# A change to a kernel

A Trainium2 kernel in raw Bass. Each change is traced through the code before it is run; then its result is given, and at the end why.

## The inputs

From the reference program:

~~~python
kernel_name = 'mk_flamingo_gated_d4_seqx_r8_d158c9'
~~~

The reference program's inputs, by name, type and shape:

~~~text
x: float32 [32, 64, 128]
ctx_1024: float32 [32, 64, 128]
mask_BxSxS2_bf0: bool [32, 64, 64]
mask_BxS2_bf1: bool [32, 64]
g_xattn: float32 [4]
g_ffn: float32 [4]
L0_ffn_gate_w: float32 [16, 128]
L0_ffn_w_gate_up: float32 [16, 128, 128]
L0_ffn_w_down: float32 [16, 64, 128]
L0_ffn_shared_w_gate: float32 [352, 128]
L0_ffn_shared_w_up: float32 [352, 128]
L0_ffn_shared_w_down: float32 [128, 352]
L0_ffn_shared_gate_w: float32 [1, 128]
L1_xattn_wq: float32 [128, 128]
L1_xattn_bq: float32 [128]
L1_xattn_wk: float32 [128, 128]
L1_xattn_bk: float32 [128]
L1_xattn_wv: float32 [128, 128]
L1_xattn_bv: float32 [128]
L1_xattn_wo: float32 [128, 128]
L1_xattn_bo: float32 [128]
L1_ffn_Wr: float32 [128, 8]
L1_ffn_br: float32 [8]
L1_ffn_W1: float32 [8, 128, 512]
L1_ffn_b1: float32 [8, 512]
L1_ffn_g1: float32 [8, 512]
L1_ffn_be1: float32 [8, 512]
L1_ffn_W2: float32 [8, 512, 128]
L1_ffn_b2: float32 [8, 128]
L1_ffn_g2: float32 [8, 128]
L1_ffn_be2: float32 [8, 128]
L2_xattn_W_Q: float32 [128, 128]
L2_xattn_W_K: float32 [128, 128]
L2_xattn_W_V: float32 [128, 128]
L2_xattn_W_O: float32 [128, 128]
L2_ffn_Wg: float32 [4, 128]
L2_ffn_bg: float32 [4]
L2_ffn_Wi: float32 [512, 128]
L2_ffn_Wo: float32 [128, 512]
L2_ffn_A: float32 [4, 4, 128]
L2_ffn_B: float32 [4, 512, 4]
L3_xattn_ln_x_g: float32 [128]
L3_xattn_ln_x_b: float32 [128]
L3_xattn_ln_l_g: float32 [128]
L3_xattn_ln_l_b: float32 [128]
L3_xattn_qn_g: float32 [64]
L3_xattn_kn_g: float32 [64]
L3_xattn_Wq: float32 [128, 1024]
L3_xattn_Wkv: float32 [128, 2048]
L3_xattn_Wout: float32 [1024, 128]
L3_xattn_bout: float32 [128]
L3_ffn_qw: float32 [128, 128]
L3_ffn_qb: float32 [128]
L3_ffn_kw: float32 [128, 32]
L3_ffn_kb: float32 [32]
L3_ffn_vw: float32 [128, 32]
L3_ffn_vb: float32 [32]
L3_ffn_ow: float32 [128, 128]
L3_ffn_ob: float32 [128]
L3_ffn_gate_w: float32 [128, 8]
L3_ffn_w1: float32 [8, 128, 256]
L3_ffn_w2: float32 [8, 256, 128]
L3_ffn_norm1_w: float32 [128]
L3_ffn_norm2_w: float32 [128]
~~~

## The kernel

This version passes the check below. Parts that the changes do not touch are left out, as marked.

~~~python
from contextlib import ExitStack
import concourse.bass as bass
from concourse import mybir
F32 = mybir.dt.float32
I32 = mybir.dt.int32
U32 = mybir.dt.uint32
U8 = mybir.dt.uint8
ALU = mybir.AluOpType
ACT = mybir.ActivationFunctionType
AX = mybir.AxisListType.X
P = 128
BATCH, SEQ, D = 32, 64, 128
TILES = 4
# ... lines 14 to 41 left out
        self.engine, self.sem, self.n = None, sem, 0
    def on(self, engine):
        self.engine = engine
# ... lines 45 to 92 left out
def build(nc, args, out):
    ctx = ExitStack()
    with ctx:
# ... lines 96 to 111 left out
        tg = sb("tg", [P, 8])
# ... lines 113 to 115 left out
        bout3 = sb("bout3", [P, D])
# ... lines 117 to 147 left out
        banks = [ctx.enter_context(nc.psum_tensor(f"bank{i}", [P, 512], F32)) for i in range(8)]
# ... lines 149 to 187 left out
        def layer_norm(dve, link, jobs, by_pool=False, twice=False):
# ... lines 189 to 235 left out
        def rms_last(dve, link):
# ... lines 237 to 247 left out
            link(dve.scalar_tensor_tensor(x[:, :, :], rows, tg[:, 7:8], x[:, :, :], ALU.mult, ALU.add))
# ... lines 249 to 274 left out
        def top_two(dve, link, scores, n, at, with_best=None):
# ... lines 276 to 284 left out
        def one_hots(dve, link, dst, tmp, place, n):
            iota = k_const["iota"][:, 0:n].unsqueeze(1).to_broadcast([P, TILES, n])
            link.last_of([dve.tensor_tensor(dst, iota, place[:, :, 0:1].to_broadcast([P, TILES, n]), ALU.is_equal),
                          dve.tensor_tensor(tmp, iota, place[:, :, 1:2].to_broadcast([P, TILES, n]), ALU.is_equal)])
            link(dve.tensor_tensor(dst, dst, tmp, ALU.add))
        def spread(dve, link, dst, tmp, place, first, second, n):
            iota = k_const["iota"][:, 0:n].unsqueeze(1).to_broadcast([P, TILES, n])
            def wide(a):
                return a.to_broadcast([P, TILES, n])
# ... lines 294 to 298 left out
        class KeysValues:
# ... lines 300 to 323 left out
            def place_values(self, dve, t, bank):
# ... lines 325 to 327 left out
                own = k_const["pmask"].unsqueeze(1).unsqueeze(1).to_broadcast([P, PAIR, HP // 2, 16])
# ... lines 329 to 331 left out
            def key_blocks(self, engine, t):
                engine.tensor_tensor(kx[:, 2 * t:2 * t + 2, :, :],
                                     kT[:, t * P:(t + 1) * P].rearrange("p (b k) -> p b k", k=SEQ)
                                     .unsqueeze(2).to_broadcast([P, PAIR, GROUP, SEQ]),
                                     k_const["hmask"].unsqueeze(1).unsqueeze(3).to_broadcast([P, PAIR, GROUP, SEQ]),
# ... lines 337 to 342 left out
        def attention(prev, turn_no, after, w, kv, kv_waits, q_bias, neg, finish):
# ... lines 344 to 350 left out
            oT = [small[:, 384 + D * i:384 + D * (i + 1)] for i in range(2)]
            row_sum = k_const["row_sum"].rearrange("p (i m) -> p i m", i=2)
            def body(block, q_done, q_ready, scored,
                     s_ready, p_ready, turned, pT_ready, mixed, oT_ready, done, taken):
# ... lines 355 to 359 left out
                def _(pe):
                    def scores(t):
                        if t >= 2:
                            pe.wait_ge(s_ready, 2 * t - 2)
                        if neg is not None:
                            for g in range(HEADS // GROUP):
                                pe.matmul(banks[2 * (t % 2) + g][:, :], ident,
                                          neg[:, t, :].unsqueeze(1).to_broadcast([P, GROUP, SEQ]), start=True, stop=False)
# ... lines 368 to 390 left out
                    def mix(t):
# ... lines 392 to 394 left out
                        if t >= 2:
                            pe.wait_ge(taken, t - 1)
# ... lines 397 to 409 left out
                    def project(t):
                        pe.wait_ge(oT_ready, t + 1)
                        pe.matmul(o_bank(t)[:, 2 * P:2 * P + D], oT[t % 2], w["wo"],
                                  start=True, stop=True).then_inc(done, 1)
# ... lines 414 to 437 left out
                    for step in range(TILES + 3):
                        if 0 <= step - 1 < TILES:
                            turn(step - 1)
                        if 0 <= step - 3 < TILES:
                            project(step - 3)
# ... lines 443 to 478 left out
                def _(dve):
# ... lines 480 to 486 left out
                    def shift(t):
                        dve.wait_ge(scored, t + 1)
                        for half in range(2):
# ... lines 490 to 495 left out
                            ins = dve.tensor_tensor(d, s, mx[:, t, hs].unsqueeze(2).to_broadcast([P, 8, SEQ]),
                                                    ALU.subtract)
                            ins.then_inc(s_ready, 1)
                    def normalise(t):
                        dve.wait_ge(mixed, t + 1)
                        link(dve.reciprocal(rc[t % 2], o_bank(t)[:, P:2 * P]))
                        dve.tensor_tensor(oT[t % 2], o_bank(t)[:, 0:P], rc[t % 2], ALU.mult).then_inc(oT_ready, 1)
                    next_rows = iter(())
                    for step in range(TILES + 3):
# ... lines 505 to 515 left out
                        if 0 <= step - 3 < TILES:
                            dve.wait_ge(done, step - 2)
                            finish(dve, link, step - 3, o_bank(step - 3)[:, 2 * P:2 * P + D]).then_inc(taken, 1)
                        if step in (4, 6):
                            dve.wait_ge(taken, step - 2)
                            next_rows = after(dve, link, (step - 4) // 2)
                            some(next_rows, 2 if after is rms_pair else 3)
                    run(next_rows)
                ends.append(Ends((s_ready, 6), (taken, 4)))
            ends = []
            stage("q_done q_ready scored s_ready p_ready turned pT_ready mixed oT_ready done taken", body)
# ... lines 527 to 546 left out
        def load_block(sp, i):
# ... lines 548 to 555 left out
            sp.dma_start(mask3_words[:, :, :], m3[i:i + 1].to_broadcast([P, TILES * PAIR, SEQ // 4]))\
# ... lines 557 to 592 left out
        def open_rows(dve, link):
# ... lines 594 to 596 left out
            link(dve.scalar_tensor_tensor(part, banks[2][:, :].rearrange("p (t d) -> p t d", t=TILES),
                                          tg[:, 0:1], xn_next[:, :, :], ALU.mult, ALU.mult))
# ... lines 599 to 617 left out
            link(dve.tensor_scalar(any2[:, :], any2[:, :], 0.5 * NEG, tg[:, 2:3], ALU.is_gt, ALU.mult))
# ... lines 619 to 630 left out
        def ffn0(i, prev, turn_no, after):
# ... lines 632 to 644 left out
            def body(block, rest_cleared, routed, halves_ready, sig_ready, comb_ready, up_done, sil_ready, weighted, hid_ready,
                     turned, hidT_ready, down_done, taken):
# ... lines 647 to 649 left out
                def _(pe):
# ... lines 651 to 679 left out
                    def down(s):
                        t, g = steps[s]
                        pe.wait_ge(hidT_ready, s + 1)
                        if g == 0 and t >= 2:
                            pe.wait_ge(taken, t - 1)
# ... lines 685 to 723 left out
                def _(pool):
                    pool.memset(h_shared[:, :, 352:384], 0.0).then_inc(rest_cleared, 1)
                    pool.wait_ge(comb_ready, 1)
                    for s, (t, g) in enumerate(steps):
                        if g < 4:
                            pool.wait_ge(sil_ready, s + 1)
                            q = sil[s % 2][:, 0:256].rearrange("p (e f) -> p e f", e=4)
                            c = comb[:, t, 4 * g:4 * g + 4].unsqueeze(2).to_broadcast([P, 4, 64])
# ... lines 732 to 737 left out
                def _(dve):
# ... lines 739 to 770 left out
                    for s in range(n + 2):
# ... lines 772 to 774 left out
                        if s >= 2 and steps[s - 2][1] == 4:
                            t = steps[s - 2][0]
                            dve.wait_ge(down_done, s - 1)
                            dve.scalar_tensor_tensor(x[:, t, :], banks[6 + t % 2][:, 0:D], tg[:, 4:5], x[:, t, :],
                                                     ALU.mult, ALU.add).then_inc(taken, 1)
                            if t % 2 == 1:
                                dve.wait_ge(taken, t + 1)
                                next_rows = after(dve, link, t // 2)
                    run(next_rows)
                ends.append(Ends((hid_ready, len(steps) - 1), (taken, 4)))
            stage("cleared routed halves sig comb up sil weighted hid turned hidT down taken", body)
            return ends[0]
        def ffn1(prev, turn_no, after):
# ... lines 788 to 804 left out
            def body(block, x_done, routed, half_ready, sig_ready, up_done, hT_ready, squares_summed, squared, down_done,
# ... lines 806 to 916 left out
                def _(dve):
# ... lines 918 to 921 left out
                    link(dve.tensor_tensor(lg, banks[3][:, 0:32].rearrange("p (t e) -> p t e", t=TILES),
                                           k_f1["br"].unsqueeze(1).to_broadcast([P, TILES, 8]), ALU.add))
# ... lines 924 to 999 left out
                    rows = [after(dve, link, pair) for pair in range(2)]
                    for pair in range(2):
                        own = slice(2 * pair, 2 * pair + 2)
                        link(dve.scalar_tensor_tensor(x[:, own, :], total[:, own, :], tg[:, 5:6], x[:, own, :], ALU.mult,
# ... lines 1004 to 1013 left out
        def ffn2(prev, turn_no, after):
# ... lines 1015 to 1023 left out
            def body(block, routed, shifted, exp_ready, comb_ready, up_done, r_ready,
                     sum_ready, turned, gT_ready, down_done, taken):
                @block.tensor
                def _(pe):
# ... lines 1028 to 1041 left out
                    def turn(t):
# ... lines 1043 to 1050 left out
                        if t >= 2:
                            pe.wait_ge(taken, t - 1)
# ... lines 1053 to 1072 left out
                                act.wait_ge(up_done, 4 * t + e + 1)
                                if t >= 2 and e == 0:
                                    act.wait_ge(turned, t - 1)
                                act.activation(r[t % 2][e], banks[e][:, :], ACT.Relu,
                                               scale=comb[:, t, e:e + 1]).then_inc(r_ready, 1)
                        if t >= 1:
                            act.wait_ge(turned, t)
                            if t >= 3:
                                act.wait_ge(down_done, t - 2)
                            act.copy(gT[(t - 1) % 2], banks[4 + (t - 1) % 2][:, :]).then_inc(gT_ready, 1)
                @block.gpsimd
                def _(pool):
                    for pair in range(2):
                        give_root(pool, 2)
                @block.vector
                def _(dve):
                    link = dve_steps.on(dve)
                    link(dve.memset(lg, NEG))
                    dve.wait_ge(routed, 1)
                    link(dve.tensor_tensor(lg[:, :, 0:4], banks[6][:, 0:16].rearrange("p (t e) -> p t e", t=TILES),
                                           k_f2["bg"].unsqueeze(1).to_broadcast([P, TILES, 4]), ALU.add))
                    def shift(best):
                        dve.tensor_tensor(shifted_lg, lg[:, :, 0:4], best[:, :, 0:1].to_broadcast([P, TILES, 4]),
                                          ALU.subtract).then_inc(shifted, 1)
                    best, place = top_two(dve, link, lg, 8, 160, with_best=shift)
                    one_hots(dve, link, comb, tmp, place, 4)
                    dve.wait_ge(exp_ready, 1)
                    link(dve.tensor_reduce(den[:, :, 0], ex, AX, ALU.add))
                    link(dve.reciprocal(den, den))
                    link(dve.tensor_tensor(ex, ex, den.to_broadcast([P, TILES, 4]), ALU.mult))
                    link(dve.tensor_tensor(comb, comb, ex, ALU.mult))
                    dve.sem_inc(comb_ready, 1)
                    next_rows = iter(())
                    for t in range(TILES + 1):
                        some(next_rows, 3)
                        if t < TILES:
                            dve.wait_ge(r_ready, 4 * t + 2)
                            link(dve.tensor_tensor(r[t % 2][0], r[t % 2][0], r[t % 2][1], ALU.add))
                            some(next_rows, 1)
                            dve.wait_ge(r_ready, 4 * t + 3)
                            link(dve.tensor_tensor(r[t % 2][0], r[t % 2][0], r[t % 2][2], ALU.add))
                            dve.wait_ge(r_ready, 4 * t + 4)
                            dve.tensor_tensor(r[t % 2][0], r[t % 2][0], r[t % 2][3], ALU.add).then_inc(sum_ready, 1)
                        if t >= 1:
                            dve.wait_ge(down_done, t)
                            dve.scalar_tensor_tensor(x[:, t - 1, :], banks[6 + (t - 1) % 2][:, 0:D], tg[:, 6:7],
                                                     x[:, t - 1, :], ALU.mult, ALU.add).then_inc(taken, 1)
                            if t % 2 == 0:
                                run(next_rows)
                                dve.wait_ge(taken, t)
                                next_rows = after(dve, link, t // 2 - 1)
                    run(next_rows)
                ends.append(Ends((r_ready, 14), (taken, 4)))
            stage("routed shifted expd comb up r sum turned gT down taken", body)
            return ends[0]
        def perceiver(prev, turn_no, after):
            ssq, rs, tmp = small[:, 0:32], small[:, 32:64], small[:, 64:96]
            k_ssq, q_ssq, k_rs, q_rs = ssq[:, 0:16], ssq[:, 16:32], rs[:, 0:16], rs[:, 16:32]
            negmax = [small[:, 96 + 8 * i:104 + 8 * i] for i in range(2)]
            rden = [small[:, 112 + 4 * j:116 + 4 * j] for j in range(2)]
            half_power = small[:, 120:136]
            oT = [work[:, 1024 * i:1024 * i + 1024].rearrange("p (j h b q) -> p j h b q", j=4, h=2, b=2) for i in range(2)]
            ksq = work[:, 2048:3072]
            k_rows = work[:, 3072:4096]
            kT = work[:, 4096:5120]
            v = [work[:, 5120 + 1040 * i:6160 + 1040 * i].rearrange("p (h d) -> p h d", d=XD + 1) for i in range(2)]
            s_sb = [work[:, 7200 + 1024 * i:8224 + 1024 * i] for i in range(2)]
            pT = work[:, 9248:10272]
            q_rows = [work[:, 10272:11296], q_more[:, :]]
            q_sq = work[:, 11296:12320]
            o_rows = work[:, 12320:12832]
            n = TILES * PAIR
            ends = []
            def body(block, latents_ready, pool_link, ones_set, q_done, q_copied, q_squared, q_summed, q_normed, q_turned,
                     q_ready, k_done, k_squared, k_summed, k_rooted, k_normed, k_turned, kT_ready, v_done, v_ready, scored,
                     scores_taken, mx_ready, p_ready, p_turned, pT_ready, mixed, o_ready, o_turned, oT_ready, done, taken):
                def half_of(a, j):
                    return a[:, 512 * j:512 * j + 512]
                def q_bank(t):
                    return 6 if t == 1 else 4
                def head_at(c, p2):
                    return 2 * c + (p2 ^ (c // 4))
                def o_of(j):
                    return banks[6 + j][:, 0:4 * (XD + 1)].rearrange("p (c d) -> p c d", c=4)
                @block.tensor
                def _(pe):
                    def queries(t):
                        for j in range(2):
                            if t >= 2:
                                pe.wait_ge(scores_taken, 2 * (2 * t - 4) + j + 1)
                            pe.matmul(banks[q_bank(t) + j][:, :], xnT[:, t * P:(t + 1) * P], half_of(k_x3["wq"], j),
                                      start=True, stop=True).then_inc(q_done, 1)
                    def values(b):
                        for j in range(2):
                            if b == 1:
                                pe.wait_ge(v_ready, j + 1)
                            elif b >= 2:
                                pe.wait_ge(pT_ready, 2 * (b - 2) + j + 1)
                            pe.matmul(banks[2 + j][:, :], cxT[:, b, :, :],
                                      k_x3["wkv"][:, 1024 + 512 * j:1536 + 512 * j], start=True, stop=True).then_inc(v_done, 1)
                    def keys(b):
                        for j in range(2):
                            if b >= 1:
                                pe.wait_ge(k_normed, 2 * b - 1 + j)
                            pe.matmul(banks[j][:, :], cxT[:, b, :, :], half_of(k_x3["wkv"], j),
                                      start=True, stop=True).then_inc(k_done, 1)
                    def turn_rows(rows, j, bank):
                        for c in range(4 * j, 4 * j + 4):
                            m = pe.transpose(bank[:, (c % 4) * P:(c % 4 + 1) * P], rows[:, c * P:(c + 1) * P], ident)
                        return m
                    def turn_keys(b):
                        for j in range(2):
                            pe.wait_ge(k_normed, 2 * b + j + 1)
                            if b >= 1:
                                pe.wait_ge(scores_taken, 2 * b - 1 + j)
                            if b % 2 == 0 and b // 2 < TILES:
                                pe.wait_ge(q_ready, b + j + 1)
                            if b % 2 == 1 and (b - 1) // 2 + 2 < TILES:
                                pe.wait_ge(q_copied, 2 * ((b - 1) // 2 + 2) + j + 1)
                            turn_rows(k_rows, j, banks[4 + j]).then_inc(k_turned, 1)
                    def turn_queries(t):
                        for j in range(2):
                            pe.wait_ge(q_normed, 2 * t + j + 1)
                            if t >= 1:
                                pe.wait_ge(scores_taken, 2 * (2 * t - 1) + j + 1)
                            turn_rows(q_rows[t % 2], j, banks[4 + j]).then_inc(q_turned, 1)
                    def scores(b):
                        pe.wait_ge(kT_ready, 2 * b + 2)
                        pe.wait_ge(q_ready, 2 * (b // 2) + 2)
                        for c in range(4):
                            for cc in (c, c + 4):
                                for h2 in range(2):
                                    r, p2 = slice(64 * h2, 64 * h2 + 64), h2 ^ (cc // 4)
                                    at = cc * P + (b % 2) * SEQ
                                    m = pe.matmul(banks[4 + cc // 4][64 * p2:64 * p2 + 64, c * P:(c + 1) * P],
                                                  qT[r, at:at + SEQ], kT[r, cc * P:(cc + 1) * P], start=True, stop=True)
                        m.then_inc(scored, 1)
                    def turn_probs(b):
                        for j in range(2):
                            pe.wait_ge(p_ready, 2 * b + j + 1)
                            if b + 1 < n:
                                pe.wait_ge(v_ready, 2 * (b + 1) + j + 1)
                            else:
                                pe.wait_ge(pT_ready, 2 * b - 1 + j)
                            turn_rows(s_sb[b % 2], j, banks[2 + j]).then_inc(p_turned, 1)
                    def mix(b):
                        for j in range(2):
                            pe.wait_ge(pT_ready, 2 * b + j + 1)
                            pe.wait_ge(v_ready, 2 * b + j + 1)
                            if b == 0:
                                pe.wait_ge(ones_set, 1)
# ... lines 1224 to 1231 stand in the diff
                                for p2 in range(2):
                                    at = c * P + 64 * p2
                                    m = pe.matmul(o_of(j)[64 * p2:64 * p2 + 64, c % 4, :], pT[:, at:at + SEQ],
                                                  v[b % 2][:, head_at(c, p2), :], start=True, stop=True)
                            m.then_inc(mixed, 1)
                    def turn_o(b):
                        pe.wait_ge(o_ready, 2 * b + 2)
                        for j in range(4):
                            m = pe.transpose(banks[7][:, j * P:(j + 1) * P], o_rows[:, j * P:(j + 1) * P], ident)
# ... lines 1241 to 1246 stand in the diff
                        m.then_inc(done, 1)
                    wait_for(pe, prev.bank0)
                    turn_pair(pe, turn_no, xn, 0, banks[0])
                    pe.wait_ge(rowsT_ready, 2 * turn_no + 1)
                    pe.wait_ge(latents_ready, 1)
                    keys(0)
                    queries(0)
                    values(0)
                    wait_for(pe, prev.all_used)
                    turn_pair(pe, turn_no, xn, 1, banks[6])
                    pe.wait_ge(rowsT_ready, 2 * turn_no + 2)
                    pe.wait_ge(latents_ready, 2)
                    queries(1)
                    turn_queries(0)
                    turn_keys(0)
                    keys(1)
                    for i in range(n + 1):
                        if i < n:
                            scores(i)
                        if i >= 1:
                            mix(i - 1)
                        if i + 1 < n:
                            values(i + 1)
                        if i % 2 == 0 and i // 2 + 2 < TILES:
# ... lines 1271 to 1276 stand in the diff
                            keys(i + 2)
                        if i + 1 < n:
# ... lines 1279 to 1286 stand in the diff
                        act.wait_ge(rows_turned, 2 * turn_no + pair + 1)
                        half = banks[6 * pair][:, 0:2 * P]
                        act.activation(xnT[:, pair * 2 * P:(pair + 1) * 2 * P], half, ACT.Identity,
                                       bias=k_x3["llb"], scale=k_x3["llg"]).then_inc(rowsT_ready, 1)
                        act.activation(cxT[:, 4 * pair:4 * pair + 4, 1, :], half.rearrange("p (b s) -> p b s", s=SEQ),
                                       ACT.Identity, bias=k_x3["llb"], scale=k_x3["llg"]).then_inc(latents_ready, 1)
                    def square_keys(b):
                        if b >= 1:
                            act.wait_ge(k_summed, b)
                        for j in range(2):
                            act.wait_ge(k_done, 2 * b + j + 1)
                            act.activation(half_of(ksq, j), banks[j][:, :], ACT.Square).then_inc(k_squared, 1)
                    def take_queries(t):
                        if t >= 2:
                            act.wait_ge(q_turned, 2 * (t - 2) + 2)
                        for j in range(2):
                            bank = banks[q_bank(t) + j][:, :]
                            act.wait_ge(q_done, 2 * t + j + 1)
                            if t == 0:
                                act.activation(half_of(q_sq, j), bank, ACT.Square).then_inc(q_squared, 1)
                            act.copy(half_of(q_rows[t % 2], j), bank).then_inc(q_copied, 1)
                    def place_queries(t):
                        if t >= 1:
                            act.wait_ge(scored, 2 * t)
                        for j in range(2):
                            act.wait_ge(q_turned, 2 * t + j + 1)
                            act.activation(half_of(qT, j), banks[4 + j][:, :], ACT.Identity,
                                           scale=scaled[:, 4:5]).then_inc(q_ready, 1)
                    def take_keys(b):
                        if b >= 1:
                            act.wait_ge(scored, b)
                        for j in range(2):
                            act.wait_ge(k_turned, 2 * b + j + 1)
                            act.copy(half_of(kT, j), banks[4 + j][:, :]).then_inc(kT_ready, 1)
                    def exps(b):
                        act.wait_ge(mx_ready, b + 1)
                        for j in range(2):
                            for c in range(4 * j, 4 * j + 4):
                                ins = act.activation(s_sb[b % 2][:, c * P:(c + 1) * P], s_sb[b % 2][:, c * P:(c + 1) * P],
                                                     ACT.Exp, bias=negmax[b % 2][:, c:c + 1])
                            ins.then_inc(p_ready, 1)
                    def take_probs(b):
                        for j in range(2):
                            act.wait_ge(p_turned, 2 * b + j + 1)
                            if b >= 1:
                                act.wait_ge(mixed, 2 * b - 1 + j)
                            act.copy(half_of(pT, j), banks[2 + j][:, :]).then_inc(pT_ready, 1)
                    def take_o(b):
                        act.wait_ge(o_turned, b + 1)
                        if b % 2 == 0 and b >= 4:
                            act.wait_ge(done, b // 2 - 1)
                        act.copy(oT[(b // 2) % 2][:, :, :, b % 2, :],
                                 banks[7][:, :].rearrange("p (j h q) -> p j h q", j=4, h=2)).then_inc(oT_ready, 1)
                    take_latents(0)
                    square_keys(0)
                    take_queries(0)
                    take_latents(1)
                    take_queries(1)
                    place_queries(0)
                    take_keys(0)
                    square_keys(1)
                    for i in range(n + 1):
                        if i < n:
                            exps(i)
                        if i % 2 == 0 and i // 2 + 2 < TILES:
                            take_queries(i // 2 + 2)
                        if i % 2 == 1 and (i + 1) // 2 < TILES:
                            place_queries((i + 1) // 2)
                        if i >= 1:
                            take_o(i - 1)
                        if i + 2 < n:
                            square_keys(i + 2)
                        if i + 1 < n:
                            take_keys(i + 1)
                        if i < n:
                            take_probs(i)
                @block.gpsimd
                def _(pool):
                    link = Chain(pool_link).on(pool)
                    pool.wait_ge(rowsT_ready, 2 * turn_no + 2)
                    for i in range(2):
                        ins = pool.memset(v[i][:, :, XD:XD + 1], 1.0)
                    ins.then_inc(ones_set, 1)
                    link(pool.memset(half_power, -0.5))
                    def root_keys(b):
                        pool.wait_ge(k_summed, b + 1)
                        if b >= 1:
                            pool.wait_ge(k_normed, 2 * b)
                        pool.tensor_tensor(k_rs, k_ssq, half_power, ALU.pow).then_inc(k_rooted, 1)
                    def square_queries(t):
                        pool.wait_ge(q_copied, 2 * t + 2)
                        pool.wait_ge(q_summed, t)
                        pool.tensor_tensor(q_sq, q_rows[t % 2], q_rows[t % 2], ALU.mult).then_inc(q_squared, 2)
                    def scale_queries(t):
                        pool.wait_ge(q_summed, t + 1)
                        link(pool.tensor_tensor(q_rs, q_ssq, half_power, ALU.pow))
                        q3 = q_rows[t % 2].rearrange("p (h d) -> p h d", d=XD)
                        pool.tensor_tensor(q3, q3, q_rs.unsqueeze(2).to_broadcast([P, HEADS, XD]),
                                           ALU.mult).then_inc(q_normed, 2)
                    root_keys(0)
                    root_keys(1)
                    square_queries(1)
                    scale_queries(1)
                    square_queries(2)
                    root_keys(2)
                    scale_queries(2)
                    root_keys(3)
                    square_queries(3)
                    root_keys(4)
                    scale_queries(3)
                    for b in range(5, n):
                        root_keys(b)
                    for pair in range(2):
                        give_root(pool, 2)
                @block.vector
                def _(dve):
                    link = dve_steps.on(dve)
                    def sums(dst, sq):
                        link(dve.tensor_reduce(dst, sq.rearrange("p (h d) -> p h d", d=XD), AX, ALU.add))
                        return dve.tensor_scalar(dst, dst, 1.0 / XD, 1e-16, ALU.mult, ALU.max)
                    def sum_keys(b):
                        dve.wait_ge(k_squared, 2 * b + 2)
                        return sums(k_ssq, ksq)
                    def sum_queries(t):
                        dve.wait_ge(q_squared, 2 * t + 2)
                        if t >= 1:
                            dve.wait_ge(q_normed, 2 * t)
                        return sums(q_ssq, q_sq)
                    def scale_half(dst, src, by):
                        return dve.tensor_tensor(dst.rearrange("p (h d) -> p h d", d=XD),
                                                 src.rearrange("p (h d) -> p h d", d=XD),
                                                 by.unsqueeze(2).to_broadcast([P, 8, XD]), ALU.mult)
                    def scale_keys(b):
                        for j in range(2):
                            if b >= 1:
                                dve.wait_ge(k_turned, 2 * b - 1 + j)
                            scale_half(half_of(k_rows, j), banks[j][:, :], k_rs[:, 8 * j:8 * j + 8]).then_inc(k_normed, 1)
                    def take_values(b):
                        if b >= 2:
                            dve.wait_ge(mixed, 2 * (b - 2) + 2)
                        for j in range(2):
                            dve.wait_ge(v_done, 2 * b + j + 1)
                            dve.tensor_copy(v[b % 2][:, 8 * j:8 * j + 8, 0:XD],
                                            banks[2 + j][:, :].rearrange("p (h d) -> p h d", d=XD)).then_inc(v_ready, 1)
                    def mask_and_max(b):
                        dve.wait_ge(scored, b + 1)
                        s3 = s_sb[b % 2].rearrange("p (c j) -> p c j", c=8)
                        nb = neg3[:, b, :, :].rearrange("p a s -> p (a s)")
                        for j in range(2):
                            if b >= 2:
                                dve.wait_ge(p_turned, 2 * (b - 2) + j + 1)
                            dve.tensor_tensor(s3[:, 4 * j:4 * j + 4, :],
                                              banks[4 + j][:, :].rearrange("p (c j) -> p c j", c=4),
                                              nb.unsqueeze(1).to_broadcast([P, 4, P]), ALU.add).then_inc(scores_taken, 1)
                        dve.wait_ge(scores_taken, 2 * b + 2)
                        dve.tensor_reduce(negmax[b % 2], s3, AX, ALU.max, negate=True).then_inc(mx_ready, 1)
                    def divide(b):
                        dve.wait_ge(mixed, 2 * b + 2)
                        if b >= 1:
                            dve.wait_ge(o_turned, b)
                        link.last_of([dve.reciprocal(rden[j].unsqueeze(2), o_of(j)[:, :, XD:XD + 1]) for j in range(2)])
                        for j in range(2):
                            dve.tensor_tensor(o_rows[:, 256 * j:256 * j + 256].rearrange("p (c d) -> p c d", c=4),
                                              o_of(j)[:, :, 0:XD], rden[j].unsqueeze(2).to_broadcast([P, 4, XD]),
                                              ALU.mult).then_inc(o_ready, 1)
                    def take(t):
                        dve.wait_ge(done, t + 1)
                        link(dve.scalar_tensor_tensor(x[:, t, :], banks[6][:, 384:384 + D], tg[:, 3:4], x[:, t, :],
                                                      ALU.mult, ALU.add))
                        dve.tensor_tensor(x[:, t, :], x[:, t, :], bout3[:, :], ALU.add).then_inc(taken, 1)
                    sum_keys(0).then_inc(k_summed, 1)
                    link.last_of([sum_queries(0)])
                    dve.sem_inc(q_summed, 1)
                    run(rsqrt(dve, link, q_rs, q_ssq, tmp[:, 0:16]))
                    for j in range(2):
                        dve.wait_ge(q_copied, 2)
                        q = half_of(q_rows[0], j)
                        scale_half(q, q, q_rs[:, 8 * j:8 * j + 8]).then_inc(q_normed, 1)
                    dve.wait_ge(k_rooted, 1)
# ... lines 1466 to 1473 stand in the diff
                            mask_and_max(i)
                        if i >= 1:
                            divide(i - 1)
                        if i in (0, 1, 3):
                            sum_queries((i + 3) // 2).then_inc(q_summed, 1)
                        if i + 1 < n:
# ... lines 1480 to 1487 stand in the diff
                ends.append(Ends((k_normed, 16), (taken, 4)))
            stage("latents plink ones_set q_done q_copied q_sq q_summed q_normed q_turned q_ready k_done k_sq k_summed k_rooted "
                  "k_normed k_turned kT_ready v_done v_ready scored scores_taken mx_ready p_ready p_turned pT_ready mixed "
                  "o_ready o_turned oT_ready done taken", body)
            return ends[0]
        def ffn3(prev, turn_no):
            probs = small[:, 72:104].rearrange("p (t e) -> p t e", t=TILES)
            tot = small[:, 136:140].rearrange("p (t s) -> p t s", t=TILES)
            wts = small[:, 140:148].rearrange("p (t s) -> p t s", t=TILES)
            comb = small[:, 256:288].rearrange("p (t e) -> p t e", t=TILES)
            chosen = small[:, 288:320].rearrange("p (t e) -> p t e", t=TILES)
            tmp = small[:, 320:352].rearrange("p (t e) -> p t e", t=TILES)
            ran = small[:, 352:392].rearrange("p (t e) -> p t e", t=TILES + 1)
            gT = [work[:, 512 * i:512 * i + 512] for i in range(16)]
            capacity = float(int(1.25 * BATCH * SEQ * 2 / 8))
            EXPERTS, LEAD = 8, 3
            def body(block, routed, tanh_done, chosen_ready, ranked, comb_ready, up_done, g_ready, down_done, added):
                def y_of(e):
                    return banks[4 + e % 2][:, :].rearrange("p (t d) -> p t d", t=TILES)
                @block.tensor
                def _(pe):
                    turn_pairs(pe, prev, turn_no, xn)
                    wait_for(pe, prev.all_used)
                    pe.wait_ge(rowsT_ready, 2 * turn_no + 2)
                    for t in range(TILES):
                        m = pe.matmul(banks[6][:, t * 8:(t + 1) * 8], xnT[:, t * P:(t + 1) * P], k_f3["wr"],
                                      start=True, stop=True)
                    m.then_inc(routed, 1)
                    def up(e):
                        for n in (2 * e, 2 * e + 1):
                            if n >= 2:
                                pe.wait_ge(g_ready, n - 1)
                            pe.matmul(banks[n % 2][:, :], k_f3["w1"][:, n * P:(n + 1) * P], xnT[:, :],
                                      start=True, stop=True).then_inc(up_done, 1)
                    def ranks():
                        pe.wait_ge(chosen_ready, 1)
                        for t in range(TILES):
                            pe.matmul(banks[7][:, t * 8:(t + 1) * 8], k_const["tri"], chosen[:, t, :],
                                      start=True, stop=False)
                            m = pe.matmul(banks[7][:, t * 8:(t + 1) * 8], ones[:, :], ran[:, t, :],
                                          start=False, stop=True)
                        m.then_inc(ranked, 1)
                    def down(e):
                        pe.wait_ge(g_ready, 2 * e + 2)
                        if e >= 2:
                            pe.wait_ge(added, e - 1)
                        for t in range(TILES):
                            for c in range(2):
                                m = pe.matmul(y_of(e)[:, t, :], gT[2 * e + c][:, t * P:(t + 1) * P],
                                              k_f3["w2"][:, (2 * e + c) * D:(2 * e + c + 1) * D],
                                              start=(c == 0), stop=(c == 1))
                        m.then_inc(down_done, 1)
                    for s in range(EXPERTS + LEAD):
                        if s < EXPERTS:
                            up(s)
                        if s == LEAD - 1:
                            ranks()
                        if s >= LEAD:
                            down(s - LEAD)
                        if s == 2:
                            turn_context(pe)
                        if s == 3:
                            sum_over_time(pe)
                        if s == 4:
                            context_keys(pe)
                        if s in (6, 7):
                            context_values(pe, s - 6)
                        if s == EXPERTS + 1:
                            turn_normed_context(pe)
                @block.gpsimd
                def _(pool):
                    square_context(pool)
                    for norm in range(3):
                        give_root(pool, 4)
                    give_root(pool, 4)
                @block.scalar
                def _(act):
                    take_pairs(act, turn_no)
                    act.wait_ge(routed, 1)
                    act.activation(probs, banks[6][:, 0:32].rearrange("p (t e) -> p t e", t=TILES), ACT.Tanh,
# ... lines 1568 to 1577 left out
                def _(dve):
# ... lines 1579 to 1591 left out
                    link(dve.tensor_tensor(wts, best[:, :, 0:2], tot.to_broadcast([P, TILES, 2]), ALU.mult))
# ... lines 1593 to 1624 left out
        def prepare(block, first_loaded, prep_loaded, set_up, means, evacuated, tanh_done):
# ... lines 1626 to 1652 left out
            def _(pe):
# ... lines 1654 to 1661 left out
                for e in range(8):
                    for c in range(4):
                        m = pe.matmul(banks[e // 4][:, (e % 4) * D:(e % 4 + 1) * D],
                                      k_f1["be1"][:, e * 4 + c:e * 4 + c + 1].to_broadcast([P, P]),
# ... lines 1666 to 1671 left out
                for n, k in enumerate((k_x1, k_a3)):
                    m = pe.matmul(banks[0][:, n * D:(n + 1) * D], k["bv"].to_broadcast([P, P]), k["wo"],
# ... lines 1674 to 1685 left out
            def _(act):
                act.wait_ge(first_loaded, 48)
                act.activation(tg[:, :], gates[:, :], ACT.Tanh).then_inc(tanh_done, 1)
# ... lines 1689 to 1693 left out
            def _(dve):
# ... lines 1695 to 1707 left out
                for c in range(4):
                    g1 = k_f1["g1"][:, c:32:4]
                    m = dve.tensor_tensor(w_f1d[:, c, :, 0:D], w_f1d[:, c, :, 0:D],
                                          g1.unsqueeze(2).to_broadcast([P, 8, D]), ALU.mult)
# ... lines 1712 to 1715 left out
                dve.tensor_scalar(bout3[:, :], k_x3["bout"], tg[:, 3:4], None, ALU.mult)
# ... lines 1717 to 1721 left out
                dve.tensor_scalar(bo1[:, :], bo1[:, :], tg[:, 1:2], None, ALU.mult)
# ... lines 1723 to 1736 left out
        roots.update(asked=0, given=0)
        for i in range(BLOCKS):
          with ExitStack() as of_block:
# ... lines 1740 to 1742 left out
            prev = attention(prev, 1, norm_pair_by_pool, k_x1, kv1, [], scaled[:, 0:1], None,
                             add_gated(lambda t: tg[:, 1:2], bo1[:, :]))
# ... lines 1745 to 1855 left out
~~~

## The check

Each version is built for the chip and then run in the instruction-level simulator with its race detector on. The run must end, and the outputs must be finite and agree with the reference within bounds. A version can fail by a data race, a semaphore race, a deadlock, NaN or inf, wrong values, a read of memory that it has not written, or a refusal by the build. The simulator fills memory that was never written with NaN and refuses most reads of bytes that still belong to an earlier tile.

## Change 1, to the kernel above

~~~diff
--- before.py
+++ after.py
@@ -1224,8 +1224,6 @@
                                 pe.wait_ge(q_copied, 2 + j + 1)
                             if j == 0 and b >= 1:
                                 pe.wait_ge(o_ready, 2 * b)
-                            if j == 0 and b >= 3 and b % 2 == 1:
-                                pe.wait_ge(taken, (b - 1) // 2)
                             if j == 1 and b >= 1:
                                 pe.wait_ge(oT_ready, b)
                             for c in range(4 * j, 4 * j + 4):
@@ -1241,6 +1239,8 @@
                         m.then_inc(o_turned, 1)
                     def project(t):
                         pe.wait_ge(oT_ready, 2 * t + 2)
+                        if t >= 1:
+                            pe.wait_ge(taken, t)
                         for k in range(8):
                             m = pe.matmul(banks[6][:, 384:384 + D], oT[t % 2][:, k // 2, k % 2, :, :],
                                           k_x3["wout"][:, k * D:(k + 1) * D], start=(k == 0), stop=(k == 7))
@@ -1271,6 +1271,8 @@
                             queries(i // 2 + 2)
                         if i % 2 == 1 and (i + 1) // 2 < TILES:
                             turn_queries((i + 1) // 2)
+                        if i in (4, 6, 7):
+                            project((i - 3) // 2)
                         if i >= 1:
                             turn_o(i - 1)
                         if i + 2 < n:
@@ -1279,8 +1281,8 @@
                             turn_keys(i + 1)
                         if i < n:
                             turn_probs(i)
-                        if i in (3, 5, 7, 8):
-                            project(i // 2 - 1)
+                        if i == n:
+                            project(TILES - 1)
                 @block.scalar
                 def _(act):
                     def take_latents(pair):
@@ -1466,8 +1468,6 @@
                     scale_keys(0)
                     take_values(0)
                     for i in range(n + 1):
-                        if i in (4, 6, 8):
-                            take((i - 4) // 2)
                         if i + 1 < n:
                             sum_keys(i + 1).then_inc(k_summed, 1)
                         if i < n:
@@ -1480,8 +1480,8 @@
                             dve.wait_ge(k_rooted, i + 2)
                             scale_keys(i + 1)
                             take_values(i + 1)
-                        if i == n:
-                            take(TILES - 1)
+                        if i in (4, 6, 7, 8):
+                            take((i - 3) // 2 if i < n else TILES - 1)
                         if i in (7, 8):
                             dve.wait_ge(taken, 2 * i - 12)
                             run(after(dve, link, i - 7))
~~~

### Trace

1. The hunks in order.
 - Hunk 1, in `mix(b)`: removes `pe.wait_ge(taken, (b - 1) // 2)` for odd b >= 3. Touches bank 6 (`o_of(0)`) and semaphore `taken`.
 - Hunk 2, `project(t)`: adds `pe.wait_ge(taken, t)` for t >= 1. Touches bank 6 columns 384:512 and `taken`.
 - Hunk 3, PE loop: `project((i - 3) // 2)` at i = 4, 6, 7, placed before `turn_o(i - 1)`; t = 0, 1, 2.
 - Hunk 4, PE loop: `project` at i = 3, 5, 7, 8 goes; `project(TILES - 1)` runs at i = 8.
 - Hunk 5, DVE loop: `take` at the head of i = 4, 6, 8 goes.
 - Hunk 6, DVE loop: `take` at the tail of i = 4, 6, 7, 8 with t = 0, 1, 2, 3.

2. Do the indices and counts agree?
 - `(i - 3) // 2` gives 0, 1, 2 for i = 4, 6, 7 on both engines, and tile 3 comes at i = 8 on both.
 - `project` increments `done` once and `take(t)` waits `done` >= t + 1, so 1, 2, 3, 4 match.
 - `taken` reaches 4, matching `Ends(... (taken, 4))`. The `after` waits are 2·7 − 12 = 2 and 2·8 − 12 = 4; by then `taken` is due to be 3 and 4.
 - No count is off.

3. Can the new waits form a cycle?
 - `project(0)` at PE i = 4 waits `oT_ready` >= 2; `take_o(1)` runs at ACT i = 2 after `turn_o(1)` at PE i = 2.
 - `project(1)` at i = 6 waits `oT_ready` >= 4, from `take_o(3)` at ACT i = 4, and `taken` >= 1, from `take(0)` at the tail of DVE i = 4.
 - `project(2)` at i = 7 waits `oT_ready` >= 6, from `take_o(5)` at ACT i = 6, and `taken` >= 2, from the tail of DVE i = 6. Before that tail DVE needs `mixed` 12 (`mix(5)`, PE i = 6), `k_done` for keys(7) (PE i = 5) and `v_done` for values(7) (PE i = 6). All precede PE i = 7.
 - `project(3)` waits `taken` >= 3, from the tail of DVE i = 7, which needs `done` 3 from PE i = 7.
 - ACT: `take_o(4)` at i = 5 waits `done` >= 1 (PE i = 4); `take_o(6)` at i = 7 waits `done` >= 2 (PE i = 6).
 - Every wait points to earlier issued work, so the change adds no cycle.

4. Are the projection's own data protected?
 - `project(1)` rewrites bank 6 columns 384:512, which `take(0)` reads; its `taken` >= 1 wait orders that. Projects 2 and 3 wait 2 and 3.
 - `oT[t % 2]` reuse: `take_o(4)` overwrites `oT[0]` after `done` >= 1, `take_o(6)` overwrites `oT[1]` after `done` >= 2. These close.
 - Accumulation: the eight matmuls of a project follow one another on PE with start at k = 0. Each mix matmul is complete in itself (`start=True, stop=True`), so clearing the bank's bits between them loses no open sum.

5. What does `project` share bank 6 with?
 - `o_of(0)` is `banks[6][:, 0:4 * (XD + 1)]`. `v` has row width 1040 = 16·65, so XD = 64 and the span is columns 0:260. `project` uses 384:512. The bytes are disjoint but the bank and the partitions are the same.
 - The Trainium skill's PSUM page says that a TensorE write and a VectorE access in one bank and quadrant collide even at disjoint columns, that hardware does not arbitrate, and that guarding must go by bank. So order must hold at bank level.

6. Is `project(0)` at PE i = 4 ordered after `divide(3)`?
 - PE i = 4 order: `scores(4)`, `mix(3)`, `values(5)`, `project(0)`, `turn_o(3)`.
 - `mix(3)` raises `mixed` to 8. `divide(3)` at DVE i = 4 waits `mixed` >= 8, then `dve.reciprocal(rden[j]..., o_of(j)...)` and the `tensor_tensor` read bank 6. Completion is signalled by `o_ready` reaching 8.
 - The PE wait on 8 is `pe.wait_ge(o_ready, 2 * b + 2)` in `turn_o(3)`, now after `project(0)`.
 - Between `mix(3)` and `project(0)`, `values(5)` waits `pT_ready` >= 7 and 8. That is `take_probs(3)` on ACT, which follows `p_turned` 8 from PE i = 3, and says nothing of `divide(3)`.
 - `project(0)` itself waits only `oT_ready` >= 2, and the new `taken` wait is skipped at t = 0.
 - So `project(0)` can write bank 6 while `divide(3)` reads it. In the earlier order `project(0)` followed `turn_o(2)` at i = 3, whose `o_ready` >= 6 wait covered `divide(2)`.

7. Do later projects have the same gap?
 - `project(1)` at i = 6 follows `mix(5)`; `divide(5)` runs at DVE i = 6. The wait `taken` >= 1 belongs to DVE i = 4, before that divide. Open.
 - `project(2)` at i = 7 follows `mix(6)`; `divide(6)` runs at DVE i = 7, while `taken` >= 2 belongs to the tail of i = 6. Open.
 - `project(3)` at i = 8 follows `turn_o(7)`, which waits `o_ready` >= 16. Closed.

8. Does the removed wait in `mix` leave `take` exposed?
 - `take(0)` reads `banks[6][:, 384:384 + D]` at the tail of DVE i = 4, after `divide(3)` and `take_values(5)`.
 - `mix(4)` at PE i = 5 writes bank 6, j = 0. Its waits are `pT_ready` >= 9, `v_ready` >= 9 and `o_ready` >= 8. The last is met by `divide(3)`, before `take(0)`.
 - On PE ahead of it, `turn_probs(4)` waits `v_ready` up to 12, met by `take_values(5)`, still before `take(0)`. `scores(5)` waits `kT_ready` 12, which goes back to `scale_keys(5)`, again before `take(0)`.
 - Nothing waits `taken` >= 1 there, so `mix(4)` against `take(0)` is a second unordered pair in bank 6. `mix(6)` against `take(1)` and `mix(7)` against `take(2)` repeat it: their `o_ready` waits of 12 and 14 are met by `divide(5)` and `divide(6)`, each before the take of that trip.
 - The old wait covered only odd b because projects then followed even mixes. With the new order mixes 4, 6 and 7 need it.

9. Could timing separate the first pair on every schedule?
 - DVE at i = 4 must do `sum_keys(5)` and `mask_and_max(4)` before `divide(3)`, while PE does two matmuls of `values(5)` before eight matmuls into bank 6. No semaphore forces these apart, and the values bank waits are unrelated to the divide.
 - Values themselves would come out right if accesses were merely interleaved, since the columns differ. The fault is the unordered bank access.

10. Weighing. Counts, progress and byte-level reuse hold. Bank 6 loses its order in two ways: `project(0)`, `project(1)`, `project(2)` against `divide(3)`, `divide(5)`, `divide(6)`, and `mix(4)`, `mix(6)`, `mix(7)` against `take(0)`, `take(1)`, `take(2)`. The first met is `project(0)` against `divide(3)` in PE trip 4. The forecast is a PSUM bank conflict on bank 6 reported as a data race; the remaining doubt is whether the detector works by bank or by byte.

Verdict before the run: it fails with a data race (chance of passing: 9 in 100).

### Result

The version failed with a data race.

~~~text
PsumBankConflict: PSUM bank conflict (core 0): DVE READ(bank6) and the earlier PE WRITE(bank6) both use PSUM bank 6, partitions 0-31, and nothing orders them: the earlier instruction is PE instruction #1105 and engine DVE is only synchronized with PE instructions through #1095.
Prior Instruction I-1774 :  PE Matmult out=[dt.float32@bank6_set+384:[[512, 128], [1, 128]]] in=[dt.float32@w_x3_set+4102:[[4230, 128], [1, 128]], dt.float32@work_set+896:[[12896, 128], [1, 128]]] start_tensor_calc=False stop_tensor_calc=True tile_size=(128, 128) tile_position=(0, 0)  update:S[done_12]++1
Current Instruction I-4348 : DVE Reciprocal wait:S[o_turned_12]>=3 out=[dt.float32@small_set+112:[[976, 128], [1, 4]]] in=[dt.float32@bank6_set+64:[[512, 128], [65, 4]]]  update:S[dve_steps_1]++1
~~~

## Trying a fix

Step 6 holds: PE #1105 (I-1774) ends `project(0)`; DVE I-4348, waiting `o_turned_12` >= 3, is `divide(3)` reading bank 6, covered only through #1095. The moved `project` needs `o_ready` >= 2i first. Steps 7 and 8 name the rest; mixes 4, 6, 7 need `taken`.

~~~diff
--- before.py
+++ after.py
@@ -1225,4 +1225,6 @@
                             if j == 0 and b >= 1:
                                 pe.wait_ge(o_ready, 2 * b)
+                            if j == 0 and b in (4, 6, 7):
+                                pe.wait_ge(taken, (b - 1) // 2)
                             if j == 1 and b >= 1:
                                 pe.wait_ge(oT_ready, b)
@@ -1273,4 +1275,5 @@
                             turn_queries((i + 1) // 2)
                         if i in (4, 6, 7):
+                            pe.wait_ge(o_ready, 2 * i)
                             project((i - 3) // 2)
                         if i >= 1:
~~~

The waits `o_ready` >= 8, 12, 14 put projects 0, 1, 2 after `divide(3)`, `divide(5)`, `divide(6)`; `taken` >= 1, 2, 3 puts mixes 4, 6, 7 after takes 0, 1, 2. The new risk is a cycle, but each divide needs only the mix already issued, and each take only the project of the preceding PE trip. Later increments of both semaphores depend on later PE work, so no semaphore race is expected. A pass is likely. Chance of passing: 93 in 100.

The patched version passed the check.

The pass confirms the order for bank 6 in the simulator; neither added wait was tested alone, and the patched version was not run on a chip. The patch cures the fault but gives up the overlap of projects 0 to 2 with the divides. The forecast's "each divide needs only the mix already issued" is false: `divide(3)` also waits `o_turned` >= 3 and follows `mask_and_max(4)`. A take likewise follows `take_values`. All that PE work is earlier.

## Why change 1 failed

The deciding rule, in the message and on the Trainium skill's PSUM page, is order by bank and partitions, not bytes. Before the change, `turn_o(2)` put `project(0)` after `divide(2)`, and the removed `taken` wait held the next mix until the take was done.

A chip could be harmed too: the page says such collisions raise an error and colliding reads mostly return wrong data, if the two overlap in time (not run).

The trace in hindsight. The forecast of a data race was right. Step 6 decided it, using the bank rule in step 5, and named the exact pair. The result settles the doubt in step 10: the detector works by bank and partitions, since columns 384:512 and 0:260 do not overlap.

The further pairs in steps 7 and 8 are not shown by the failing run, but recounting supports them. The patched version orders them all, with `o_ready` >= 12 and 14 for projects 1 and 2 and `taken` >= 1, 2, 3 for mixes 4, 6, 7. Its pass agrees with step 3: the added waits also point to work issued earlier.

To carry over. When a PSUM write is moved on the PE queue, find which wait ahead of its new place covers another engine's last read of that bank, and test it by bank and partitions even if the columns are disjoint. When a read of a bank is moved later, as `take` was here, check in the same way the next PE write to that bank.
